# A change to a kernel

A Trainium2 kernel in raw Bass. Each change is traced through the code before it is run; then its result is given, and at the end why.

## The inputs

The reference program's inputs, by name, type and shape:

~~~text
x: float32 [4, 512, 512]
ctx_1024: float32 [4, 512, 256]
L0_attn_weight_qkv: float32 [768, 512]
L0_attn_weight_proj: float32 [512, 512]
L0_xattn_in_proj_w: float32 [512, 256]
L0_xattn_conv_w: float32 [512, 4]
L0_xattn_conv_b: float32 [512]
L0_xattn_x_proj_w: float32 [48, 512]
L0_xattn_dt_proj_w: float32 [512, 16]
L0_xattn_dt_proj_b: float32 [512]
L0_xattn_A_log: float32 [512, 16]
L0_xattn_D: float32 [512]
L0_ffn_lut: float32 [16]
L0_ffn_gate_idx: int32 [1376, 512]
L0_ffn_up_idx: int32 [1376, 512]
L0_ffn_down_idx: int32 [512, 1376]
~~~

## The kernel

This version passes the check below. Parts that the changes do not touch are left out, as marked.

~~~python
import concourse.bass as bass
from concourse import mybir
from contextlib import ExitStack
S, L, H = 4, 512, 512
QT, HD = 4, 32
DM, DI, DS, DR, TAPS = 256, 512, 16, 16, 4
P = 128
LQ = L // S
ET = DI // P
HT = H // P
NG = 4
NQ = DS // NG
STEPS = NQ * ET
RING = 4
F = 1376
FT = -(-F // P)
FLAST = F - (FT - 1) * P
EPS = 1e-5
MASKED = -1e30
PRIMED = 1
def decoder_kernel(nc, xT, x, ctxT, wqkvT, wpT, ipT, chan, xpT, dtT, lut, idx, ident_c, headsum_c, spread_c,
                   pick_c, out):
    f32, bf16, i32 = mybir.dt.float32, mybir.dt.bfloat16, mybir.dt.int32
    ALU, ACT, AX = mybir.AluOpType, mybir.ActivationFunctionType, mybir.AxisListType
    x1_scratch = nc.dram_tensor("x1_scratch", [S, L, H], f32, kind="Internal").ap()
    y_scratch = nc.dram_tensor("y_scratch", [S, DI, L], f32, kind="Internal").ap()
    x2_scratch = nc.dram_tensor("x2_scratch", [S, L, H], f32, kind="Internal").ap()
    wd_scratch = nc.dram_tensor("wd_scratch", [FT, P, H], f32, kind="Internal").ap()
    top = ExitStack()
    with top:
        def sem(name, ctx=top):
            return ctx.enter_context(nc.semaphore(name))
        ident = top.enter_context(nc.sbuf_tensor("ident", [P, P], f32))
        banks = top.enter_context(nc.psum_tensor("banks", [P, 8, 512], f32))
        stats = top.enter_context(nc.sbuf_tensor("stats", [P, 4, 6], f32))
        meanvar = top.enter_context(nc.sbuf_tensor("meanvar", [P, 4, 2], f32))
        vareps = top.enter_context(nc.sbuf_tensor("vareps", [P, 4], f32))
        rstd = top.enter_context(nc.sbuf_tensor("rstd", [P, 4], f32))
        shift = top.enter_context(nc.sbuf_tensor("shift", [P, 4], f32))
        minus_half = top.enter_context(nc.sbuf_tensor("minus_half", [P, 4], f32))
        stage1(nc, top, ident, banks, (stats, meanvar, vareps, rstd, shift, minus_half), xT, x, ctxT, wqkvT, wpT,
               ipT, chan, xpT, dtT, ident_c, headsum_c, spread_c, pick_c, x1_scratch, y_scratch)
        stage234(nc, top, ident, banks, (stats, meanvar, vareps, rstd, shift, minus_half), lut, idx,
                 x1_scratch, y_scratch, x2_scratch, wd_scratch, out)
def stage1(nc, top, ident, banks, ln, xT, x, ctxT, wqkvT, wpT, ipT, chan, xpT, dtT, ident_c, headsum_c,
           spread_c, pick_c, x1_scratch, y_scratch):
    f32, bf16 = mybir.dt.float32, mybir.dt.bfloat16
    ALU, ACT, AX = mybir.AluOpType, mybir.ActivationFunctionType, mybir.AxisListType
    stats, meanvar, vareps, rstd, shift, minus_half = ln
    ctx = ExitStack()
    with ctx:
        def sb(name, shape, dt=f32):
            return ctx.enter_context(nc.sbuf_tensor(name, shape, dt))
        def sem(name):
            return ctx.enter_context(nc.semaphore(name))
        wqkv = sb("wqkv", [P, HT, 6 * P])
        wp = sb("wp", [P, QT, H])
        ip = sb("ip", [P, DM // P, DI])
        ch = sb("ch", [P, ET, TAPS + 3 + DS])
        xp_w = sb("xp_w", [P, ET, 3 * DS])
        dt_w = sb("dt_w", [DR, DI])
        headsum = sb("headsum", [P, QT, 32])
        spread = sb("spread", [P, S * QT, P])
        pick = sb("pick", [96, 32], bf16)
        negA = sb("negA", [P, ET, DS])
        ctx_sb = sb("ctx_sb", [P, DM // P, L])
        xT_sb = sb("xT_sb", [P, HT, S, LQ])
        x_sb = sb("x_sb", [P, S, H])
        q = sb("q", [P, QT, S, LQ])
        kv = sb("kv", [P, 2, S, LQ])
        prod_b = sb("prod_b", [P, QT, S - 1, LQ])
        prob = sb("prob", [P, S, LQ])
        rowmax = sb("rowmax", [P, LQ])
        rowsum = sb("rowsum", [P, LQ])
        rowinv = sb("rowinv", [P, LQ])
        conv_in = sb("conv_in", [P, ET, TAPS - 1 + L])
        u = sb("u", [P, ET, L])
        bc_parts = sb("bc_parts", [96, L], bf16)
        bc_rest = sb("bc_rest", [32, L])
        bc_mid = sb("bc_mid", [32, L], bf16)
        dt_lo = sb("dt_lo", [DR, L])
        delta = sb("delta", [P, ET, L])
        du = sb("du", [P, ET, L])
        brep = sb("brep", [P, 2, NG, L])
        crep = sb("crep", [P, 2, NG, L])
        decay = sb("decay", [P, 2, NG, L])
        state = sb("state", [P, RING, NG, L])
        y_sb = sb("y_sb", [P, ET, L])
        conv_w = lambda et, j: ch[:, et, j:j + 1]
        conv_b = lambda et: ch[:, et, TAPS:TAPS + 1]
        dt_b = lambda et: ch[:, et, TAPS + 1:TAPS + 2]
        skip_d = lambda et: ch[:, et, TAPS + 2:TAPS + 3]
        a_log = ch[:, :, TAPS + 3:TAPS + 3 + DS]
        k, v = kv[:, 0], kv[:, 1]
        conv_acc, expneg, relu = state[:, 0], state[:, 1], state[:, 2]
        prod = [prod_b[:, :, 0:1, :], prod_b[:, :, 1:3, :],
                crep[:, 1].rearrange("p t (s l) -> p t s l", s=S)[:, :, 0:3, :],
                brep[:, 1].rearrange("p t (s l) -> p t s l", s=S)]
        pv = [prod_b[:, :, 0:1, :].rearrange("p t s l -> p (t s) l"), prod_b[:, :, 1:2, :].rearrange("p t s l -> p (t s) l")]
        (ip_in, w_in, ctx_in, xT_in, x_in, negA_ready, setup_done, inproj_out, qkv_out, xproj_out,
         delta_out, score_out, rep_out, pb_out, proj_out, nsum_done, xp_ready, qkv_ready, conv_tap, u_ready,
         bc_hi, bc_r1, bc_m, bc_lo, dtlo_ready, abs_ready, expneg_ready, onep_ready, ln_ready, corr_ready,
         base_ready, relu_ready, delta_ready, du_ready, prod_ready, masked, max_ready, sub_ready, exp_ready,
         sum_ready, inv_ready, prob_ready, pv_mul, pv_sum, rep_ready, decay_ready, dbu_ready, scan_ready,
         hc_ready, res_ready, stat_ready, mv_ready, ve_ready, rstd_ready, shift_ready, x1_ready, x1_out,
         y_ready, y_out, half_ready, dbu_pool) = [sem(n) for n in (
             "ip_in w_in ctx_in xT_in x_in negA_ready setup_done inproj_out qkv_out xproj_out "
             "delta_out score_out rep_out pb_out proj_out nsum_done xp_ready qkv_ready conv_tap u_ready "
             "bc_hi bc_r1 bc_m bc_lo dtlo_ready abs_ready expneg_ready onep_ready ln_ready corr_ready "
             "base_ready relu_ready delta_ready du_ready prod_ready masked max_ready sub_ready exp_ready "
             "sum_ready inv_ready prob_ready pv_mul pv_sum rep_ready decay_ready dbu_ready scan_ready "
             "hc_ready res_ready stat_ready mv_ready ve_ready rstd_ready shift_ready x1_ready x1_out "
             "y_ready y_out half_ready dbu_pool").split()]
        SEQ = [4, 0, 1, 2, 3, 5]
        SEQ_BANK = [4, 5, 6, 4, 5, 4]
        SEQ_AFTER = {3: 1, 4: 2, 5: 4}
        BY_POOL = (3,11)
        POOL_AT = {t - 2 if t > RING else 0: t for t in BY_POOL}
        pool_before = lambda t: sum(n < t for n in BY_POOL)
        N_DBU = STEPS - len(BY_POOL)
        N_W = 8
        PB_AT = {t: (2 * t - 4, 2 * t - 3) for t in range(2, 10)}
        PV_AT = {t + 1: ns for t, ns in PB_AT.items()}
        PROJ_AT = {max(t for t, ns in PV_AT.items() if 4 * s + 3 in ns) + 1: s for s in range(S)}
        RES_AT = {t + 1: (s,) for t, s in PROJ_AT.items()}
        ITEMS = [item for t in range(STEPS)
                 for item in [("p", n) for n in PB_AT.get(t, ())] + [("out", s) for s in range(S) if PROJ_AT.get(t) == s]]
        ITEM_BANK = {item: n % 2 for n, item in enumerate(ITEMS)}
        with nc.Block() as block:
            @block.sync
            def _(sp):
                sp.dma_start(ip[:], ipT.rearrange("(t p) n -> p t n", p=P)).then_inc(ip_in, 16)
                sp.dma_start(ch[:], chan).then_inc(ip_in, 16)
                def load(b, first=False):
                    if not first:
                        sp.wait_ge(inproj_out, b * ET)
                    sp.dma_start(ctx_sb[:], ctxT.rearrange("(t p) (b l) -> p t b l", p=P, b=S)[:, :, b, :])\
                        .then_inc(ctx_in, 16)
                    if not first:
                        sp.wait_ge(qkv_out, b * 6)
                    for t in range(HT):
                        sp.dma_start(xT_sb[:, t], xT.rearrange("(t p) (s c l) -> t p s c l", p=P, s=S, c=S)[t, :, :, b, :])\
                            .then_inc(xT_in, 16)
                    if not first:
                        sp.wait_ge(x1_out, b * 16)
                    sp.dma_start(x_sb[:], x.rearrange("s (c p) h -> p s c h", p=P)[:, :, b, :]).then_inc(x_in, 16)
                load(0, first=True)
                with sp.Fori(1, S) as b:
                    load(b)
            @block.tensor
            def _(pe):
                mm = nc.tensor.matmul
                pe.sem_inc(nsum_done, PRIMED)
                pe.wait_ge(ip_in, 32)
                with pe.Fori(0, S) as b:
                    pe.wait_ge(ctx_in, b * 16 + 16)
                    pe.wait_ge(res_ready, PRIMED + b * S)
                    pe.wait_ge(rep_ready, PRIMED + b * 2 * DS)
                    for et in range(ET):
                        for t in range(DM // P):
                            last = mm(banks[:, et, :], ip[:, t, et * P:(et + 1) * P], ctx_sb[:, t, :],
                                      start=t == 0, stop=t == DM // P - 1)
                        last.then_inc(inproj_out, 1)
                    def qkv(n):
                        m = SEQ[n]
                        if n in SEQ_AFTER:
                            pe.wait_ge(qkv_ready, b * 6 + SEQ_AFTER[n])
                        for t in range(HT):
                            last = mm(banks[:, SEQ_BANK[n], :], wqkv[:, t, m * P:(m + 1) * P],
                                      xT_sb[:, t].rearrange("p s l -> p (s l)"), start=t == 0, stop=t == HT - 1)
                        last.then_inc(qkv_out, 1)
                    pe.wait_ge(w_in, N_W * 16)
                    pe.wait_ge(xT_in, b * 64 + 64)
                    pe.wait_ge(y_ready, PRIMED + b * ET)
                    qkv(0)
                    qkv(1)
                    qkv(2)
                    pe.wait_ge(xp_ready, b * ET + 4)
                    for et in range(ET):
                        pe.wait_ge(u_ready, b * ET + et + 1)
                        last = mm(banks[0:2 * DS + DR, 0, :], xp_w[:, et, :], u[:, et, :],
                                  start=et == 0, stop=et == ET - 1)
                    last.then_inc(xproj_out, 1)
                    pe.wait_ge(dtlo_ready, b + 1)
                    for et in (1, 2, 3, 0):
                        if et == 0:
                            pe.wait_ge(bc_r1, b + 1)
                        mm(banks[:, et, :], dt_w[:, et * P:(et + 1) * P], dt_lo[:],
                           start=True, stop=True).then_inc(delta_out, 1)
                    qkv(3)
                    def repeat_rows(g, rs):
                        for r in rs:
                            if g == 0:
                                bank = 6 + r % 2
                                if r == 0:
                                    pe.wait_ge(qkv_ready, b * 6 + 3)
                            else:
                                bank = 2 + r % 2
                                if g == 1 and r < 2:
                                    pe.wait_ge(relu_ready, b * ET + ET)
                            if g or r >= 2:
                                pe.wait_ge(rep_ready, PRIMED + b * 2 * DS + 2 * NG * g + r - 1)
                            row = (DS if r >= NG else 0) + NG * g + r % NG
                            mm(banks[:, bank, :], pick[:, row:row + 1].to_broadcast([96, P]), bc_parts[:],
                               start=True, stop=True).then_inc(rep_out, 1)
                    pe.wait_ge(bc_lo, b + 1)
                    pe.wait_ge(bc_m, b * 2 + 2)
                    repeat_rows(0, (0, 1))
                    qkv(4)
                    repeat_rows(0, (2, 3))
                    qkv(5)
                    repeat_rows(0, (4, 5))
                    pe.wait_ge(relu_ready, b * ET + ET)
                    pe.wait_ge(prod_ready, b * 16 + 16)
                    for i in range(S):
                        for qt in range(QT):
                            last = mm(banks[32 * i:32 * i + 32, 0, 0:(i + 1) * LQ], headsum[:, qt, :],
                                      prod[i][:, qt].rearrange("p j l -> p (j l)"),
                                      start=qt == 0, stop=qt == QT - 1)
                        last.then_inc(score_out, 1)
                    repeat_rows(0, (6, 7))
                    def wait_for_bank(item):
                        n = ITEMS.index(item)
                        if n >= 2:
                            kind, last = ITEMS[n - 2]
                            if kind == "p":
                                pe.wait_ge(pv_mul, b * 16 + last + 1)
                            else:
                                pe.wait_ge(res_ready, PRIMED + b * S + last + 1)
                    def repeat_probs(n):
                        i, qt = divmod(n, QT)
                        if n == 0:
                            pe.wait_ge(prob_ready, b + 1)
                        wait_for_bank(("p", n))
                        mm(banks[:, ITEM_BANK["p", n], 0:(i + 1) * LQ], spread[:, n, :],
                           prob[:, 0:i + 1, :].rearrange("p j l -> p (j l)"), start=True, stop=True)\
                            .then_inc(pb_out, 1)
                    def project(s):
                        pe.wait_ge(pv_sum, PRIMED + b * 16 + 4 * s + 4)
                        wait_for_bank(("out", s))
                        for qt in range(QT):
                            last = mm(banks[:, ITEM_BANK["out", s], :], q[:, qt, s, :], wp[:, qt, :],
                                      start=qt == 0, stop=qt == QT - 1)
                        last.then_inc(proj_out, 1)
                    for t in range(STEPS):
                        g, et = t // ET, t % ET
                        if g < NQ - 1 and (t == 0 or et < 3 and t > 0):
                            if t == 0:
                                repeat_rows(1, (0, 1))
                            repeat_rows(g + 1, (2 * et + 2, 2 * et + 3))
                        if et == 3 and g + 2 < NQ:
                            repeat_rows(g + 2, (0, 1))
                        if t in PB_AT:
                            for n in PB_AT[t]:
                                repeat_probs(n)
                        if t in PROJ_AT:
                            project(PROJ_AT[t])
                        if t == 0:
                            pe.wait_ge(qkv_ready, b * 6 + 6)
                            pe.wait_ge(rep_ready, PRIMED + b * 2 * DS + 2 * NG)
                        pe.wait_ge(hc_ready, PRIMED + b * STEPS + t + 1)
                        for n in range(NG):
                            last = mm(banks[:, 4 + et, :], ident[:], state[:, t % RING, n, :],
                                      start=(g == 0 and n == 0), stop=(g == NQ - 1 and n == NG - 1))
                        last.then_inc(nsum_done, 1)
            @block.scalar
            def _(act):
                A = nc.scalar.activation
                act.dma_start(wqkv[:], wqkvT.rearrange("(t p) n -> p t n", p=P)).then_inc(w_in, 16)
                act.dma_start(xp_w[:], xpT.rearrange("(t p) n -> p t n", p=P)).then_inc(w_in, 16)
                act.dma_start(dt_w[:], dtT).then_inc(w_in, 16)
                act.dma_start(pick[:], pick_c).then_inc(w_in, 16)
                act.dma_start(headsum[:], headsum_c).then_inc(w_in, 16)
                act.dma_start(spread[:], spread_c).then_inc(w_in, 16)
                act.dma_start(wp[:], wpT.rearrange("(t p) n -> p t n", p=P)).then_inc(w_in, 16)
                act.dma_start(ident[:], ident_c).then_inc(w_in, 16)
                act.wait_ge(ip_in, 32)
                A(negA[:], a_log, ACT.Exp).then_inc(negA_ready, 1)
                act.sem_inc(rep_ready, PRIMED)
                act.wait_ge(setup_done, 4)
                with act.Fori(0, S) as b:
                    act.wait_ge(conv_tap, PRIMED + b * 16)
                    for et in range(ET):
                        act.wait_ge(inproj_out, b * ET + et + 1)
                        A(conv_in[:, et, TAPS - 1:], banks[:, et, :], ACT.Copy).then_inc(xp_ready, 1)
                    def keep_qkv(n):
                        m = SEQ[n]
                        act.wait_ge(qkv_out, b * 6 + n + 1)
                        dst = q[:, m] if m < QT else kv[:, m - QT]
                        A(dst.rearrange("p s l -> p (s l)"), banks[:, SEQ_BANK[n], :], ACT.Copy).then_inc(qkv_ready, 1)
                    act.wait_ge(pv_sum, PRIMED + b * 16)
                    act.wait_ge(res_ready, PRIMED + b * S)
                    act.wait_ge(y_ready, PRIMED + b * ET)
                    keep_qkv(0)
                    for et in range(ET):
                        act.wait_ge(conv_tap, PRIMED + b * 16 + 12 + et + 1)
                        A(u[:, et, :], conv_acc[:, et, :], ACT.Silu).then_inc(u_ready, 1)
                    keep_qkv(1)
                    keep_qkv(2)
                    act.wait_ge(xproj_out, b + 1)
                    A(dt_lo[:], banks[2 * DS:2 * DS + DR, 0, :], ACT.Copy).then_inc(dtlo_ready, 1)
                    A(bc_parts[0:32, :], banks[0:32, 0, :], ACT.Copy).then_inc(bc_hi, 1)
                    act.wait_ge(nsum_done, PRIMED + b * STEPS)
                    for n, et in enumerate((1, 2, 3, 0)):
                        if et == 0:
                            act.wait_ge(bc_r1, b + 1)
                            A(bc_mid[:], bc_rest[:], ACT.Copy).then_inc(bc_m, 1)
                            A(bc_parts[32:64, :], bc_rest[:], ACT.Copy).then_inc(bc_m, 1)
                        act.wait_ge(delta_out, b * ET + n + 1)
                        A(expneg[:, et, :], banks[:, et, :], ACT.Abs, bias=dt_b(et)).then_inc(abs_ready, 1)
                    act.wait_ge(abs_ready, b * ET + ET)
                    A(expneg[:], expneg[:], ACT.Exp, scale=-1.0).then_inc(expneg_ready, 1)
                    def keep_rows(g, rs):
                        for r in rs:
                            act.wait_ge(rep_out, b * 2 * DS + 2 * NG * g + r + 1)
                            dst = brep if r < NG else crep
                            bank = 6 + r % 2 if g == 0 else 2 + r % 2
                            A(dst[:, g % 2, r % NG, :], banks[:, bank, :], ACT.Copy).then_inc(rep_ready, 1)
                    act.wait_ge(dbu_ready, PRIMED + b * N_DBU)
                    act.wait_ge(hc_ready, PRIMED + b * STEPS)
                    keep_qkv(3)
                    keep_rows(0, (0, 1))
                    act.wait_ge(onep_ready, b + 1)
                    A(delta[:], conv_acc[:], ACT.Ln).then_inc(ln_ready, 1)
                    keep_qkv(4)
# ... lines 326 to 347 left out
            def _(dve):
                V = nc.vector
# ... lines 350 to 356 left out
                with dve.Fori(0, S) as b:
# ... lines 358 to 391 left out
                    def softmax_difference():
                        dve.wait_ge(score_out, b * S + S)
                        for i in range(S - 1):
                            V.memset(banks[32 * i:32 * i + 32, 0, (i + 1) * LQ:], MASKED).then_inc(masked, 1)
                        dve.wait_ge(masked, b * 3 + 3)
                        sc = banks[:, 0, :].rearrange("p (j l) -> p j l", j=S)
                        V.tensor_reduce(rowmax[:], sc.rearrange("p j l -> p l j"), AX.X, ALU.max).then_inc(max_ready, 1)
                        dve.wait_ge(max_ready, b + 1)
                        V.tensor_tensor(prob[:], sc, rowmax[:].unsqueeze(1).to_broadcast([P, S, LQ]), ALU.subtract)\
                            .then_inc(sub_ready, 1)
                    def softmax_quotient():
                        dve.wait_ge(exp_ready, b + 1)
                        V.tensor_reduce(rowsum[:], prob[:].rearrange("p j l -> p l j"), AX.X, ALU.add)\
                            .then_inc(sum_ready, 1)
                        dve.wait_ge(sum_ready, b + 1)
                        V.reciprocal(rowinv[:], rowsum[:]).then_inc(inv_ready, 1)
                        dve.wait_ge(inv_ready, b + 1)
                        V.tensor_tensor(prob[:], prob[:], rowinv[:].unsqueeze(1).to_broadcast([P, S, LQ]), ALU.mult)\
                            .then_inc(prob_ready, 1)
                    def pv_product(n):
                        i, qt = divmod(n, QT)
                        dve.wait_ge(pb_out, b * 16 + n + 1)
                        if n == 0:
                            dve.wait_ge(qkv_ready, b * 6 + 6)
                        if n >= 2:
                            dve.wait_ge(pv_sum, PRIMED + b * 16 + n - 1)
                        V.tensor_tensor(pv[n % 2][:, 0:i + 1, :],
                                        banks[:, ITEM_BANK["p", n], 0:(i + 1) * LQ].rearrange("p (j l) -> p j l", l=LQ),
                                        v[:, 0:i + 1, :], ALU.mult).then_inc(pv_mul, 1)
                    def pv_total(n):
                        i, qt = divmod(n, QT)
                        dve.wait_ge(pv_mul, b * 16 + n + 1)
                        V.tensor_reduce(q[:, qt, i, :], pv[n % 2][:, 0:i + 1, :].rearrange("p j l -> p l j"),
                                        AX.X, ALU.add).then_inc(pv_sum, 1)
                    def residual(s):
                        dve.wait_ge(proj_out, b * S + s + 1)
                        if s == 0:
                            dve.wait_ge(x_in, b * 16 + 16)
                        V.tensor_tensor(x_sb[:, s, :], banks[:, ITEM_BANK["out", s], :], x_sb[:, s, :], ALU.add)\
                            .then_inc(res_ready, 1)
                        dve.wait_ge(res_ready, PRIMED + b * S + s + 1)
                        V.bn_stats(stats[:, s, :], x_sb[:, s, :]).then_inc(stat_ready, 1)
                        dve.wait_ge(setup_done, 4)
                        dve.wait_ge(stat_ready, b * S + s + 1)
                        V.bn_aggr(meanvar[:, s, :], stats[:, s, :]).then_inc(mv_ready, 1)
                    def input_product(t):
                        g, et = t // ET, t % ET
                        if t >= RING:
                            dve.wait_ge(nsum_done, PRIMED + b * STEPS + t - RING + 1)
                        dve.wait_ge(rep_ready, PRIMED + b * 2 * DS + 2 * NG * g + NG)
                        dve.wait_ge(du_ready, b * ET + min(t, ET - 1) + 1)
                        V.tensor_tensor(state[:, t % RING], du[:, et:et + 1, :].to_broadcast([P, NG, L]),
                                        brep[:, g % 2], ALU.mult).then_inc(dbu_ready, 1)
                    def scan(t):
                        if t in BY_POOL:
                            dve.wait_ge(dbu_pool, b * len(BY_POOL) + pool_before(t) + 1)
                        else:
                            dve.wait_ge(dbu_ready, PRIMED + b * N_DBU + t - pool_before(t) + 1)
                        dve.wait_ge(decay_ready, b * STEPS * NG + NG * t + NG)
                        flat = state[:, t % RING].rearrange("p n l -> p (n l)")
                        V.tensor_tensor_scan(flat, decay[:, t % 2].rearrange("p n l -> p (n l)"), flat, 0.0,
                                             ALU.mult, ALU.add).then_inc(scan_ready, 1)
                    input_product(0)
                    for t in range(STEPS):
# ... lines 456 to 460 left out
                        if t == 2:
                            softmax_quotient()
                        for n in PV_AT.get(t, ()):
                            pv_product(n)
                        for n in PV_AT.get(t, ()):
                            pv_total(n)
                        for s in RES_AT.get(t, ()):
                            residual(s)
                    dve.wait_ge(mv_ready, b * S + S)
# ... lines 470 to 482 left out
            def _(pool):
                G = nc.gpsimd
# ... lines 485 to 497 left out
                    def input_product(t):
                        g, et = t // ET, t % ET
                        pool.wait_ge(nsum_done, PRIMED + b * STEPS + max(t - RING + 1, 0))
                        pool.wait_ge(rep_ready, PRIMED + b * 2 * DS + 2 * NG * g + NG)
                        pool.wait_ge(du_ready, b * ET + ET)
                        G.tensor_tensor(state[:, t % RING], du[:, et:et + 1, :].to_broadcast([P, NG, L]),
                                        brep[:, g % 2], ALU.mult).then_inc(dbu_pool, 1)
# ... lines 505 to 522 left out
def stage234(nc, top, ident, banks, ln, lut, idx, x1_scratch, y_scratch, x2_scratch, wd_scratch, out):
    f32, f32r, i32 = mybir.dt.float32, mybir.dt.float32r, mybir.dt.int32
    ALU, ACT, AX = mybir.AluOpType, mybir.ActivationFunctionType, mybir.AxisListType
    stats, meanvar, vareps, rstd, shift, minus_half = ln
    ctx = ExitStack()
    with ctx:
        def sb(name, shape, dt=f32):
            return ctx.enter_context(nc.sbuf_tensor(name, shape, dt))
        def sem(name):
            return ctx.enter_context(nc.semaphore(name))
# ... lines 533 to 550 left out
        WD, HG, HTILE = FT * H, 512, FT * P
# ... lines 552 to 575 left out
        TT = S * L // P
        GT = 4
        TB = S * L // 512
        RR = 4
        LEAF_ROLE = [0, 1, 2, 3, 1, 3, 2, 4]
        MUX = [(0, 1, 1), (2, 3, 1), (0, 2, 2), (1, 3, 1), (2, 4, 1), (1, 2, 2), (0, 1, 3)]
        MUX_LEAVES = [2, 4, 4, 6, 7, 7, 7]
        MUX_AFTER = {2: 2, 5: 5, 6: 6}
        LEAF_AFTER = {4: 1, 5: 2, 6: 3}
        LEAF_AFTER_LAST = {1: 5, 2: 4, 3: 6}
        ROLES = [(None, 0, 1, 3, 2), (None, 2, 3, 1, 0)]
        def buffer(role, c, parity):
            return leaf[:, ROLES[parity][role], :] if role else w32[:, c, :]
        def X2T_BANK(b, ht):
            return (6 + ht) % 8 if b < 3 else 6 + ht % 2
        ORDER = [("split", 4), ("split", 5), ("norm", 0), ("norm", 1), ("split", 6), ("norm", 2), ("norm", 3),
# ... lines 592 to 595 left out
        with nc.Block() as block:
            @block.sync
            def _(sp):
                def load_idx(f, c):
                    sp.dma_start(idx_sb[:, c, :], idx[f, :, c * H:(c + 1) * H]).then_inc(idx_in[c], 16)
                def next_idx(f, c):
                    sp.wait_ge(mux_ready, f * 21 + 7 * c + 7)
                    load_idx(f + 1, c)
                def store_x2(b):
                    sp.wait_ge(x2_ready, b * 4 + 4)
                    sp.dma_start(x2_scratch[b].rearrange("(t p) h -> p t h", p=P), x1b[b]).then_inc(x2_out, 16)
                def store_wd(f):
                    sp.wait_ge(mux_ready, f * 21 + 21)
                    sp.dma_start(wd_scratch[f], w32[:, 2, :]).then_inc(wd_stored, 16)
# ... lines 610 to 651 left out
                def residual(b):
                    pe.wait_ge(x1_in[b], 16)
                    for lt in range(4):
                        if b:
                            pe.wait_ge(x2_ready, (b - 1) * 4 + lt + 1)
                        mm(banks[:, 2 + lt, :], ident[:], x1b[b][:, lt, :], start=True, stop=False)
                        if lt == 0:
                            pe.wait_ge(gated_pool if b else gated, max(b, 1))
                        for et in range(4):
                            last = mm(banks[:, 2 + lt, et * P:(et + 1) * P], yb[b][:, et, lt * P:(lt + 1) * P],
                                      ident[:], start=False, stop=et == 3)
                        last.then_inc(sum_out, 1)
                def x2_over(b):
                    pe.wait_ge(x2_ready, b * 4 + 4)
                    for ht in range(4):
                        if b:
                            pe.wait_ge(x2lo_ready, b * 4 + ht - (1 if b == 3 and ht >= 2 else 3))
                        for lt in range(4):
                            last = nc.tensor.transpose(banks[:, X2T_BANK(b, ht), lt * P:(lt + 1) * P],
                                                       x1b[b][:, lt, ht * P:(ht + 1) * P], ident[:])
                        last.then_inc(x2T_out, 1)
# ... lines 673 to 700 left out
                def down(bank, f, hi, lo):
                    rows = P if f < FT - 1 else FLAST
                    for n, (h, w) in enumerate(((hi, wd[0]), (hi, wd[1]), (lo, wd[0]))):
                        last = mm(banks[:, bank, :], h[0:rows], w[0:rows, f, :],
                                  start=f == 0 and n == 0, stop=f == FT - 1 and n == 2)
                    return last
# ... lines 707 to 716 left out
                def four_tiles(t0, first=False):
                    for d in range(4):
                        pe.wait_ge(hlo_ready, t0 + d - GT + 1)
                        if not first:
                            pe.wait_ge(res_ready, t0 + d - 3)
                        for f in range(FT):
                            last = down(4 + d, f, h_hi[d % 2][:, f, :], h_lo[d % 2][:, f, :])
                        last.then_inc(down_out, 1)
# ... lines 725 to 728 left out
            def _(act):
                A = nc.scalar.activation
                def gates(b):
                    act.wait_ge(x1_in[b], 16)
                    if b >= 2:
                        act.wait_ge(gated if b == 2 else gated_pool, 1)
                    A(gate[b % 2], x1b[b], ACT.Silu).then_inc(gate_ready, 1)
                def norm_apply(b):
                    act.wait_ge(shift_ready, b + 1)
                    for lt in range(4):
                        A(x1b[b][:, lt, :], banks[:, 2 + lt, :], ACT.Identity, bias=shift[:, lt:lt + 1],
                          scale=rstd[:, lt:lt + 1]).then_inc(x2_ready, 1)
                def x2T_hi(b):
                    for ht in range(HT):
                        act.wait_ge(x2T_out, b * 4 + ht + 1)
                        A(x2T[:, 0, ht, b * 512:(b + 1) * 512], banks[:, X2T_BANK(b, ht), :], ACT.Copy)\
                            .then_inc(x2hi_ready, 1)
# ... lines 746 to 767 left out
                def silus(f, tb):
                    act.wait_ge(gate_up_out, f * 4 + tb + 1)
                    if not isinstance(f, int) or f or tb >= 2:
                        act.wait_ge(h_ready, f * 4 + tb - 1)
                    A(silu[:, tb % 2, :], banks[:, 2 * tb, :], ACT.Silu).then_inc(silu_ready, 1)
# ... lines 773 to 789 left out
                def tile(f, par):
                    for c in range(3):
                        leaves(f + 1, c, par)
                        silus(f, c)
                    silus(f, 3)
# ... lines 795 to 818 left out
            def _(dve):
                V = nc.vector
                def take_bit(k, f, c, parity):
                    if k == 0:
                        dve.wait_ge(idx_in[c], f * 16 + 16)
                    else:
                        if not (isinstance(f, int) and f == 0 and c == 0):
                            dve.wait_ge(mux_ready, f * 21 + 7 * c - 7 + 4 + k)
                    dst = bits[:, k - 1, :] if k else bit0[:, parity, :]
                    V.tensor_scalar(dst, idx_sb[:, c, :], 1 << k, None, ALU.bitwise_and).then_inc(bits_ready, 1)
# ... lines 829 to 846 left out
                def norm_factors(b):
                    for lt in range(4):
                        dve.wait_ge(sum_out, b * 4 + lt + 1)
                        V.bn_stats(stats[:, lt, :], banks[:, 2 + lt, :]).then_inc(stat_ready, 1)
                    for lt in range(4):
                        dve.wait_ge(stat_ready, b * 4 + lt + 1)
                        V.bn_aggr(meanvar[:, lt, :], stats[:, lt, :]).then_inc(mv_ready, 1)
                    dve.wait_ge(mv_ready, b * 4 + 4)
                    V.tensor_scalar(vareps[:], meanvar[:, :, 1], EPS, None, ALU.add).then_inc(ve_ready, 1)
                    dve.wait_ge(rstd_ready, b + 1)
                    V.scalar_tensor_tensor(shift[:], meanvar[:, :, 0], -1.0, rstd[:], ALU.mult, ALU.mult)\
                        .then_inc(shift_ready, 1)
                def x2T_lo(b):
                    for ht in range(HT):
                        dve.wait_ge(x2hi_ready, b * 4 + ht + 1)
                        V.tensor_tensor(x2T[:, 1, ht, b * 512:(b + 1) * 512], banks[:, X2T_BANK(b, ht), :],
                                        x2T[:, 0, ht, b * 512:(b + 1) * 512].bitcast(f32), ALU.subtract)\
                            .then_inc(x2lo_ready, 1)
# ... lines 865 to 879 left out
                def inner(f, tb):
                    dve.wait_ge(silu_ready, f * 4 + tb + 1)
                    V.tensor_tensor(hT[:, f, tb * 512:(tb + 1) * 512], silu[:, tb % 2, :],
                                    banks[:, 2 * tb + 1, :], ALU.mult).then_inc(h_ready, 1)
                def tile(f, par, last=False):
                    for c in range(3):
                        select(f + 1, c, par, last=last and c == 2)
                        inner(f, c)
                    inner(f, 3)
# ... lines 889 to 926 left out
            def _(pool):
                G = nc.gpsimd
                def stage2_rstd(b):
                    pool.wait_ge(ve_ready, b + 1)
                    if b:
                        pool.wait_ge(x2_ready, 4 * b)
                    G.tensor_tensor(rstd[:], vareps[:], minus_half[:], ALU.pow).then_inc(rstd_ready, 1)
                def gate_y(b):
                    pool.wait_ge(gate_ready, b + 1)
                    pool.wait_ge(y_in[b], 16)
                    G.tensor_tensor(yb[b], yb[b], gate[b % 2], ALU.mult).then_inc(gated_pool, 1)
                def top_and_leaf7(f, c, par):
                    parity = (par + c) % 2
                    pool.wait_ge(idx_in[c], f * 16 + 16)
                    if not (isinstance(f, int) and f == 0 and c == 0):
                        pool.wait_ge(mux_ready, f * 21 + 7 * c)
                    G.tensor_tensor(pool_wait_here[:, 0:1], minus_half[:, 0:1], minus_half[:, 0:1], ALU.add)
                    G.tensor_scalar(bits[:, 2, :], idx_sb[:, c, :], 8, None, ALU.is_ge).then_inc(top_ready, 1)
                    pool.wait_ge(bits_ready, f * 9 + 3 * c + 1)
                    G.tensor_tensor(pool_wait_here[:, 1:2], minus_half[:, 0:1], minus_half[:, 0:1], ALU.add)
                    G.tensor_scalar(buffer(4, c, parity), bit0[:, parity, :], table_gap[:, 7:8], table[:, 14:15],
                                    ALU.mult, ALU.add).then_inc(leaf7_ready, 1)
                def low_part(f, c, par):
                    if c:
                        pool.wait_ge(whi_ready, f * 2 + c)
                        G.tensor_tensor(wgu[:, par, c - 1, 1, :], w32[:, c - 1, :],
                                        wgu[:, par, c - 1, 0, :].bitcast(f32), ALU.subtract).then_inc(wlo_ready, 1)
# ... lines 954 to 966 left out
                def tile(f, par):
                    for c in range(3):
                        top_and_leaf7(f, c, par)
                        low_part(f, c, par)
# ... lines 971 to 982 left out
def kernel(**inputs):
# ... lines 984 to 987 left out
    def arr(name):
        return np.asarray(inputs[name])
# ... lines 990 to 996 left out
    def tiles(w):
        return np.concatenate([w, w[:FT * P - F]], axis=0).reshape(FT, P, H)
# ... lines 999 to 1009 left out
    pick = np.tile(np.eye(32), (3, 1)).astype(ml_dtypes.bfloat16)
# ... lines 1011 to 1029 left out
    for name, a in arrays.items():
        a = arrays[name] = np.ascontiguousarray(a)
        args[name] = nc.dram_tensor(f"in_{name}", a.shape, mybir.dt.from_np(a.dtype), kind="ExternalInput").ap()
    out = nc.dram_tensor("out_0", (S, L, H), mybir.dt.float32, kind="ExternalOutput").ap()
    decoder_kernel(nc, out=out, **args)
    r = run_bass_kernel_spmd(nc, [{f"in_{n}": a for n, a in arrays.items()}], core_ids=[0])
    return r.results[0]["out_0"]
~~~

## The check

Each version is built for the chip and then run in the instruction-level simulator with its race detector on. The run must end, and the outputs must be finite and agree with the reference within bounds. A version can fail by a data race, a semaphore race, a deadlock, NaN or inf, wrong values, a read of memory that it has not written, or a refusal by the build. The simulator fills memory that was never written with NaN and refuses most reads of bytes that still belong to an earlier tile.

## Change 1, to the kernel above

~~~diff
--- before.py
+++ after.py
@@ -122,7 +122,7 @@
         PB_AT = {t: (2 * t - 4, 2 * t - 3) for t in range(2, 10)}
         PV_AT = {t + 1: ns for t, ns in PB_AT.items()}
         PROJ_AT = {max(t for t, ns in PV_AT.items() if 4 * s + 3 in ns) + 1: s for s in range(S)}
-        RES_AT = {t + 1: (s,) for t, s in PROJ_AT.items()}
+        RES_AT = {t + 2: (s,) for t, s in PROJ_AT.items()}
         ITEMS = [item for t in range(STEPS)
                  for item in [("p", n) for n in PB_AT.get(t, ())] + [("out", s) for s in range(S) if PROJ_AT.get(t) == s]]
         ITEM_BANK = {item: n % 2 for n, item in enumerate(ITEMS)}
~~~

### Trace

1. The diff has one hunk. `RES_AT = {t + 1: ...}` becomes `RES_AT = {t + 2: ...}`. It alters which step of the Vector loop calls `residual(s)`. That call touches `proj_out`, `x_in`, `res_ready`, `stat_ready`, `mv_ready`, `x_sb`, `stats`, `meanvar` and PSUM bank 0 or 1 through `ITEM_BANK["out", s]`. No shape or allocation changes.

2. Tables by hand.
 - `PB_AT`: t=2 (0,1), t=3 (2,3), t=4 (4,5), t=5 (6,7), t=6 (8,9), t=7 (10,11), t=8 (12,13), t=9 (14,15).
 - `PV_AT` is one step later: t=3 (0,1) up to t=7 (8,9) and t=10 (14,15).
 - `PROJ_AT`: `4*s+3` is 3, 7, 11, 15, found in `PV_AT` at 4, 6, 8, 10, so `PROJ_AT` = {5:0, 7:1, 9:2, 11:3}.
 - `RES_AT` was {6:0, 8:1, 10:2, 12:3} and is now {7:0, 9:1, 11:2, 13:3}.

3. Does any residual fall off the loop? `STEPS` = 4*4 = 16 and the last key is 13, so all four still run. The later `dve.wait_ge(mv_ready, b * S + S)` is still reached by count. This point closes.

4. `ITEMS` does not depend on `RES_AT`. Its order is p0..p7 at 0..7, out0 at 8, p8 at 9, p9 at 10, p10 at 11, p11 at 12, out1 at 13, p12 at 14, p13 at 15, p14 at 16, p15 at 17, out2 at 18, out3 at 19. The bank is the index mod 2, so out0 and p9 both use bank 0.

5. Who waits for the residual? `wait_for_bank(item)` looks two items back. For p9, `ITEMS[8]` is ("out", 0), so TensorE executes `pe.wait_ge(res_ready, PRIMED + b * S + last + 1)`, which at b=0 is `res_ready >= 2`. The priming increment gives 1, so residual(0)'s increment is needed. The only printed increment of stage 1's `res_ready` is in `residual`.

6. First trips. At t=2, p0 and p1 have indices 0 and 1 and do not wait on a bank. p2 waits for `pv_mul >= 1` and p3 for `pv_mul >= 2`. Both products are in the Vector loop at t=3, ahead of anything that needs p2. Nothing here moved.

7. Middle trip. At PE t=5, p6 and p7 go, then `project(0)` waits for `pv_sum >= PRIMED + 4`, met by Vector t=4, and for p6's bank through `("p", 6)`, index 6: `pv_mul >= 7`. Vector reaches `pv_product(6)` at t=6 without a residual. So out0 issues and `proj_out` becomes 1.

8. At PE t=6, p8 (index 9) waits on p7: `pv_mul >= 8`, met by Vector t=6. It issues and `pb_out` reaches 9. Then p9 waits for `res_ready >= 2`. Could Vector supply that?

9. Vector at t=6 formerly ran products 6 and 7, their totals, then `residual(0)`. Now `RES_AT.get(6)` is empty. At t=7 it runs `for n in PV_AT.get(t, ())` over (8, 9) first. `pv_product(8)` waits for `pb_out >= 9`, met. `pv_product(9)` waits for `pb_out >= 10`, which only p9's matmul gives. `residual(0)` stands after both product and total loops of that step.

10. Cycle: PE's p9 waits for residual(0). residual(0) stands behind `pv_product(9)` on the Vector queue, which waits for p9. The Trainium skill describes each engine as running its own instruction stream and the Vector queue as strict FIFO, so residual(0) cannot overtake. Nothing on another engine increments `pb_out` or `res_ready` in the printed lines. Both waits are unconditional at b=0.

11. Does something else fail earlier? The removed work at Vector t=6 took with it waits on `proj_out`, `x_in`, `res_ready`, `setup_done` and `stat_ready`. Between there and the block Vector touches `state`, `pv` and bank 1 reads. These keep their own `pb_out`, `nsum_done` and `dbu_ready` waits. Bank 0 still holds out0, and p9 is held off by its own wait, so no overwrite occurs. The left-out lines 456 to 460 do not alter the printed order of products before residuals in one step.

12. The same shape would recur for p13 (index 15) waiting on out1 (13): residual(1) at Vector t=9 stands behind `pv_product(13)`, `PV_AT[9]` = (12, 13). It would never be reached.

13. Weighing: the cycle at p9 is met on every schedule in the first batch, and no race precedes it in the printed lines. The forecast is a hang.

Verdict before the run: it deadlocks (chance of passing: 2 in 100).

### Result

The version deadlocked.

~~~text
DeadlockException: Deadlock detected!
simulate(): machine quiescent with 26 timeline(s) still parked — deadlock:
  Core 0: DVE waits for PE, PE waits for DVE.
  The program has branches, so an instruction said to be still to come may never run.
  Core 0: DVE is stuck at I-1185 (EventSemaphore, just before kernel.py:418): pb_out (Sem113) is 9 and must be >= 10. PE I-309 (Matmult, kernel.py:235) adds 1 on each pass of its loop, and PE is stuck in that loop at I-396; 15 more instructions would add to it.
  Core 0: PE is stuck at I-396 (Matmult, kernel.py:235): res_ready (Sem149) is 1 and must be >= 2. DVE I-1195 (TensorTensor, kernel.py:430) would add 1, but comes 5 instructions after I-1185, where DVE is stuck; 3 more instructions would add to it.
  Core 0: ACT is stuck at I-827 (EventSemaphore, just before kernel.py:332): scan_ready 
~~~

## Trying a fix

Step 10 found this cycle, and step 12 its repeat at p13: DVE's `pb_out` is 9 of 10, PE's `res_ready` 1 of 2. The cut ACT entry, on `scan_ready`, likely follows. Within each later step, `residual(s)` must precede the products; `t + 2` can stay.

~~~diff
--- before.py
+++ after.py
@@ -461,10 +461,10 @@
                         if t == 2:
                             softmax_quotient()
+                        for s in RES_AT.get(t, ()):
+                            residual(s)
                         for n in PV_AT.get(t, ()):
                             pv_product(n)
                         for n in PV_AT.get(t, ()):
                             pv_total(n)
-                        for s in RES_AT.get(t, ()):
-                            residual(s)
                     dve.wait_ge(mv_ready, b * S + S)
                     V.tensor_scalar(vareps[:], meanvar[:, :, 1], EPS, None, ALU.add).then_inc(ve_ready, 1)
~~~

At t=7 `residual(0)` needs only out0, whose bank product 6 freed at t=6, and it releases p9 before `pv_product(9)`; `residual(1)` at t=9 does so for p13. The risk is left-out lines 456 to 460, now ahead of the residual: if they likely issue `input_product(t + 1)`, at t=7 that needs `nsum_done` for step 4, which TensorE has passed. Counts and buffers stay, so a pass is expected. Chance of passing: 92 in 100.

The patched version passed the check.

The run confirms that the deadlock is gone with `t + 2` kept; it was not run on a chip. The patch cures the fault. It puts `residual(0)` back ahead of products 8 and 9, so all that is left of its move is that lines 456 to 460 of step 7 now come before it. "needs only out0" is false: `dve.wait_ge(x_in, b * 16 + 16)` also stands there. "must precede the products" is too wide: between products 8 and 9 would do, and `PV_AT` has no 11 or 13. Lines 456 to 460 were guessed.

## Why change 1 failed

Each engine takes its waits in program order, and here each of the two waits needs an increment that lies behind the other. In the passing kernel `residual(0)` ended step t = 6, ahead of the products of the next step, so the bank was released in time. A chip would hang too: by the Trainium skill's page "Trainium Architecture — The Big Picture", each engine has its own instruction stream and program counter, and the streams synchronize only through semaphores.

The trace in hindsight. The forecast was right. Steps 8 to 10 decided it and hold. Step 3 holds only as a count of the calls in the loop: its "all four still run" did not come true, since `res_ready` stood at its primed 1 and so no residual had run. Step 11 rests on a guess where it says that lines 456 to 460 "do not alter" the order; they are left out, and the reported stop agrees with it. The second cycle of step 12 is real by the code, but the failing run never reached it. In the patched version `residual(1)` at t = 9 precedes product 13, so that cycle is gone too.

To carry over. When the release of a reused buffer is moved later, find the work that waits for that release, and check that no wait ahead of the moved release on the releasing engine needs that work or anything queued behind it. With the two banks here, that work is the item two places later in the bank order, where there is one.
